# A change to a kernel

A Trainium2 kernel in raw Bass. Each change is traced through the code before it is run; then its result is given, and at the end why.

## The inputs

From the reference program:

~~~python
kernel_name = 'mk_conv_attn_hybrid_d2_conv_nchw128_r4_2dc75a'
~~~

The reference program's inputs, by name, type and shape:

~~~text
x: float32 [4, 32, 16, 16]
L0_conv_W_fc: float32 [32, 32]
L0_conv_b_fc: float32 [32]
L0_conv_gamma: float32 [32]
L0_conv_beta: float32 [32]
L1_ffn_sigma: float32 [16]
L1_ffn_phi: float32 [1024, 16]
L1_ffn_M_u: float32 [4, 3, 32, 32]
L1_ffn_M_phi_plus: float32 [4, 16, 32, 32]
L1_ffn_M_phi_minus: float32 [4, 16, 32, 32]
L1_ffn_log_weights: float32 [4]
L1_ffn_gumbel: float32 [4]
~~~

## The kernel

This version passes the check below.

~~~python
from contextlib import ExitStack
import numpy as np
import concourse.bass as bass
from concourse import mybir
ALU = mybir.AluOpType
ACT = mybir.ActivationFunctionType
F32 = mybir.dt.float32
F16 = mybir.dt.float16
I32 = mybir.dt.int32
AX_X = mybir.AxisListType.X
RMAX = bass.bass_isa.ReduceOp.max
B, C, T = 4, 32, 256
P = B * C
HT = T // 2
NX = 4
K = 16
NTAU = 3
PH = P // C
PA = P // C
NM = T // PH
NS = NM // PA
NG = 4
EG = C // NG
PAD = PH
BN_EPS = 1e-5
GN_EPS = 1e-5
LN_EPS = 1e-5
RADIUS2 = 16.0 ** 2
USCALE = 256.0
PTOP = 16.0
TINY = 1e-15
IDENT, CENTER, SAME_C, REP_K = (n * P for n in range(4))
SIGN = 4 * P
COL32 = SIGN + 2
BMASK = COL32 + B
NCONST = BMASK + B * 6
P_WT, P_BIAS, P_GAMMA, P_BETA, P_SIGMA, P_LOGW, P_GUMBEL = 0, P, P + 1, P + 2, P + 3, P + 4, P + 8
P_EXPERT = P_GUMBEL + NX
P_RANK = P_EXPERT + NX
NSMALL = P_RANK + NX
WARM_START, WARM_BN, WARM_Z, WARM_VAR = 7, 4, 4, 1
def stu_hybrid_kernel(nc, x, consts, small, mfilt, phi, mu, out):
    with ExitStack() as ctx:
        def sb(name, shape, dt=F32):
            return ctx.enter_context(nc.sbuf_tensor(name, shape, dt))
        sems = {}
        def sem(name):
            if name not in sems:
                sems[name] = ctx.enter_context(nc.semaphore("s_" + name))
            return sems[name]
        bank = [ctx.enter_context(nc.psum_tensor(f"bank{i}", [P, 512], F32)) for i in range(4)]
        quad = ctx.enter_context(nc.psum_tensor("quad", [P, 4, 512], F32))
        chainA, chainB, gbank = bank[0], bank[1], (bank[2][:, :], bank[3][:, :])
        x_sb = sb("x_sb", [P, T])
        cst = sb("cst", [P, NCONST])
        ident16 = sb("ident16", [P, P], F16)
        sml = sb("sml", [P, NSMALL])
        m_sb = sb("m_sb", [P, C * C])
        phi_sb = sb("phi_sb", [P, T])
        phis = sb("phis", [P, T])
        mu_sb = sb("mu_sb", [P, NX, C])
        mumix = sb("mumix", [P, NX, C])
        mtap = sb("mtap", [P, C])
        halfblk = sb("halfblk", [P, B, P], F16)
        hq = sb("hq", [P, 2, T], F16)
        busy = sb("busy", [P, 512], F16)
        spare = sb("spare", [P, 8])
        cover = sb("cover", [P, NX])
        mask0 = sb("mask0", [P, T + PH * PA])
        maskp = sb("maskp", [P, T])
        eps = sb("eps", [P, 4])
        lg = sb("lg", [P, 6 * NX])
        tiny = sb("tiny", [P, 32])
        wsum = sb("wsum", [P, 2, NX])
        rw = sb("rw", [P, P])
        amaxp = sb("amaxp", [P, 1])
        amaxm = sb("amaxm", [P, 2])
        rowmax = sb("rowmax", [P, 1])
        mumax = sb("mumax", [P, NX])
        gmaxp = sb("gmaxp", [P, 1])
        gmaxm = sb("gmaxm", [P, 2])
        mst = sb("mst", [P, C, C], F16)
        phst = sb("phst", [P, T], F16)
        gh = sb("gh", [P, NM, C], F16)
        gl = sb("gl", [P, NM, C], F16)
        g0 = sb("g0", [P, C])
        st = sb("st", [P, 8])
        h = sb("h", [P, T])
        blk = sb("blk", [P, B, T])
        hsq = sb("hsq", [P, T])
        thr = sb("thr", [P, 2, B])
        sqj = sb("sqj", [P, 2, T])
        hb = sb("hb", [P, T])
        hgraph = sb("hgraph", [P, B, 2, T])
        deg = sb("deg", [P, 2, B])
        rdeg = sb("rdeg", [P, 2, B])
        rdegb = sb("rdegb", [P, 2, B, C])
        rdegc = sb("rdegc", [P, T])
        xe = sb("xe", [P, 2, P])
        edgec = sb("edgec", [P, T])
        edget = sb("edget", [P, 2, B, C])
        conv = sb("conv", [P, T])
        bnst = sb("bnst", [P, B, 6])
        y = sb("y", [P, T])
        th = sb("th", [P, T])
        silu = sb("silu", [P, T])
        x1 = sb("x1", [P, T])
        wo = sb("wo", [P, T])
        xm = sb("xm", [P, T])
        sq = sb("sq", [P, T])
        std = sb("std", [P, 8])
        rstd = sb("rstd", [P, 8])
        rstdb = sb("rstdb", [P, 2, B, C])
        z = sb("z", [P, T])
        zt = sb("zt", [P, 2, B, C])
        e_sb = sb("e_sb", [P, B, 2, T])
        den = sb("den", [P, 2, B])
        o_sb = sb("o_sb", [P, T])
        t2 = sb("t2", [P, T])
        u32 = sb("u32", [P, T])
        u2 = sb("u2", [P, 2, PAD + T], F16)
        v2 = sb("v2", [P, 2, B, T], F16)
        yb = sb("yb", [P, B, T])
        res = sb("res", [P, T])
        ident = cst[:, IDENT:IDENT + P]
        logits, expl, soft, ranked, wts, onehot = (lg[:, n * NX:(n + 1) * NX] for n in range(6))
        lmax, lsum, smax, ws, sig, sc_m, isc, p2_m, sc_phi, p2_phi, lrec, bnd, fmax = \
            (tiny[:, n:n + 1] for n in range(13))
        mean, var, gstd, grstd = (st[:, n:n + 1] for n in range(4))
        bnaff = sb("bnaff", [P, 10])
        bstd, brstd, ba2, bb2, gamma2, beta2, nmean = (bnaff[:, n + 2:n + 3] for n in range(7))
        rs6 = sb("rs6", [P, 6])
        cs6 = sb("cs6", [P, 6])
        block = ctx.enter_context(nc.Block())
        mixbank = (gbank[0], quad[:, 1, :])
        gacc = (gbank[0], gbank[1], quad[:, 2, :], quad[:, 3, :])
        @block.sync
        def _(sp):
            sp.dma_start(x_sb[:, :], x).then_inc(sem("x_in"), 16)
            sp.dma_start(phi_sb[:, :], phi).then_inc(sem("phi_in"), 16)
            sp.dma_start(m_sb[:, :], mfilt).then_inc(sem("m_in"), 16)
            sp.dma_start(cst[:, :], consts).then_inc(sem("const_in"), 16)
            sp.dma_start(mu_sb[:, :, :], mu.rearrange("p (i f) -> p i f", i=NX)).then_inc(sem("mu_in"), 16)
            sp.wait_ge(sem("res"), 1)
            sp.dma_start(out, res[:, :]).then_inc(sem("out"), 16)
            sp.wait_ge(sem("out"), 16)
        @block.gpsimd
        def _(pool):
            step = [0]
            def link(ins):
                step[0] += 1
                ins.then_inc(sem("pool_step"), 1)
                pool.wait_ge(sem("pool_step"), step[0])
            link(pool.memset(halfblk[:, :, :], 0.0))
            for b in range(B):
                pool.memset(halfblk[32 * b:32 * b + 32, b, :], -0.5).then_inc(sem("halfblk"), 1)
            pool.wait_ge(sem("halfblk"), B)
            pool.memset(blk[:, :, :], 0.0).then_inc(sem("zero"), 1)
            pool.memset(u2[:, :, 0:PAD], 0.0).then_inc(sem("zero"), 1)
            pool.wait_ge(sem("amaxp"), 1)
            pool.wait_ge(sem("zero"), 2)
            pool.partition_all_reduce(gmaxp[:, :], amaxp[:, :], P, RMAX).then_inc(sem("gmaxp"), 1)
            pool.wait_ge(sem("small_in"), 16)
            pool.wait_ge(sem("h"), 1)
            pool.wait_ge(sem("gmaxp"), 1)
            pool.tensor_scalar(hb[:, :], h[:, :], sml[:, P_BIAS:P_BIAS + 1], 0.0, ALU.add, ALU.add)\
                .then_inc(sem("hb"), 1)
            pool.wait_ge(sem("const_in"), 16)
            pool.wait_ge(sem("scale_phi"), 1)
            pool.wait_ge(sem("hb"), 1)
            link(pool.tensor_scalar(phis[:, :], phi_sb[:, :], sc_phi, 0.0, ALU.mult, ALU.add))
            link(pool.tensor_tensor(phis[:, :].rearrange("p (m s) -> p m s", s=2),
                                    phis[:, :].rearrange("p (m s) -> p m s", s=2),
                                    cst[:, SIGN:SIGN + 2].unsqueeze(1).broadcast_to([P, HT, 2]), ALU.mult))
            link(pool.tensor_scalar(phst[:, :], phis[:, :], 1.0, 0.0, ALU.mult, ALU.add))
            for g in (1, 3):
                r = slice(32 * g, 32 * g + 32)
                pool.tensor_tensor(phst[r, :], phis[r, :], phst[r, :], ALU.subtract).then_inc(sem("phst"), 1)
            pool.wait_ge(sem("amaxm"), 2)
            pool.wait_ge(sem("phst"), 2)
            pool.partition_all_reduce(gmaxm[:, :], amaxm[:, :], P, RMAX).then_inc(sem("gmaxm"), 1)
            pool.wait_ge(sem("mu_in"), 16)
            pool.wait_ge(sem("wts"), 1)
            pool.wait_ge(sem("gmaxm"), 1)
            link(pool.tensor_tensor(mumix[:, :, :], mu_sb[:, :, :], wts.unsqueeze(2).broadcast_to([P, NX, C]),
                                    ALU.mult))
            link(pool.tensor_tensor(mumix[:, 0:2, :], mumix[:, 0:2, :], mumix[:, 2:4, :], ALU.add))
            link(pool.tensor_tensor(mtap[:, :], mumix[:, 0, :], mumix[:, 1, :], ALU.add))
            pool.wait_ge(sem("scale_m"), 1)
            link(pool.tensor_scalar(mtap[:, :], mtap[:, :], sc_m, 0.0, ALU.mult, ALU.add))
            link(pool.tensor_scalar(mtap[:, :], mtap[:, :], sc_phi, 0.0, ALU.mult, ALU.add))
            pool.wait_ge(sem("onehot"), 1)
            link(pool.tensor_scalar(cover[:, :], onehot, isc, 0.0, ALU.mult, ALU.add))
            for i in range(1, NX):
                link(pool.tensor_tensor(cover[:, i:i + 1], cover[:, i:i + 1], cover[:, i - 1:i], ALU.add))
            link(pool.memset(mask0[:, :], 0.0))
            for i in range(NX):
                lo = 0 if i == NX - 1 else T >> (i + 1)
                seg = mask0[:, lo:T >> i]
                pool.tensor_scalar(seg, seg, cover[:, i:i + 1], 0.0, ALU.add, ALU.add).then_inc(sem("mask"), 1)
            pool.wait_ge(sem("mask"), NX)
            for a in range(PA):
                r = slice(32 * a, 32 * a + 32)
                pool.tensor_scalar(maskp[r, :], mask0[r, PH * a:PH * a + T], 1.0, 0.0, ALU.mult, ALU.add)\
                    .then_inc(sem("mask"), 1)
            for q in range(NG):
                pool.wait_ge(sem(f"g_low{q}"), 1)
            pool.wait_ge(sem("mask"), NX + PA)
            link(pool.tensor_tensor(g0[:, :], gh[:, 0, :], gl[:, 0, :], ALU.add))
            link(pool.tensor_tensor(g0[:, :], g0[:, :], mtap[:, :], ALU.add))
            link(pool.tensor_scalar(gh[:, 0, :], g0[:, :], 1.0, 0.0, ALU.mult, ALU.add))
            pool.tensor_tensor(gl[:, 0, :], g0[:, :], gh[:, 0, :], ALU.subtract).then_inc(sem("g_ready"), 1)
        @block.scalar
        def _(act):
            act.dma_start(sml[:, :], small).then_inc(sem("small_in"), 16)
            loads = []
            def tables(func):
                loads.append(func)
                act.activation(spare[:, len(loads) - 1:len(loads)], eps[:, 0:1], func)
            def g_high(q):
                act.wait_ge(sem("g_psum"), q + 1)
                act.activation(gh[:, :, EG * q:EG * q + EG].rearrange("p m e -> p e m"),
                               gacc[q].rearrange("p (e m) -> p e m", e=EG), ACT.Copy)\
                   .then_inc(sem(f"g_high{q}"), 1)
            act.wait_ge(sem("eps"), 1)
            tables(ACT.Sqrt)
            act.wait_ge(sem("gn_mv"), 1)
            act.activation(gstd, var, ACT.Sqrt, bias=eps[:, 0:1]).then_inc(sem("gn_std"), 1)
            act.wait_ge(sem("small_in"), 16)
            act.activation(sig, sml[:, P_SIGMA:P_SIGMA + 1], ACT.Sqrt).then_inc(sem("sig"), 1)
            act.wait_ge(sem("sig"), 1)
            act.activation(sig, sig, ACT.Sqrt).then_inc(sem("sig"), 1)
            act.wait_ge(sem("h"), 1)
            act.activation(hq[:, 0, :], h[:, :], ACT.Square).then_inc(sem("hsq_high"), 1)
            act.activation(hsq[:, :], h[:, :], ACT.Square).then_inc(sem("hsq"), 1)
            act.wait_ge(sem("zero"), 1)
            for b in (2, 3):
                r = slice(32 * b, 32 * b + 32)
                act.activation(blk[r, b, :], h[r, :], ACT.Copy).then_inc(sem("blk_a"), 1)
            act.wait_ge(sem("logits"), 1)
            act.activation(expl, ranked, ACT.Exp, accum_out=lsum).then_inc(sem("expl"), 1)
            tables(ACT.Sqrt)
            act.wait_ge(sem("sqj_psum"), 1)
            act.activation(sqj[:, :, :], chainB[:, :].rearrange("p (b t) -> p b t", b=2), ACT.Copy, scale=-1.0)\
               .then_inc(sem("sqj"), 1)
            act.wait_ge(sem("xe_psum"), 1)
            act.activation(xe[:, :, :], gbank[1][:, 0:2 * P].rearrange("p (h f) -> p h f", h=2), ACT.Copy)\
               .then_inc(sem("xe"), 1)
            act.wait_ge(sem("const_in"), 16)
            act.activation(ident16[:, :], ident, ACT.Copy).then_inc(sem("ident16"), 1)
            act.wait_ge(sem("edge_psum"), 1)
            act.activation(edgec[:, :], chainA[:, 0:T], ACT.Copy).then_inc(sem("edgec"), 1)
            act.wait_ge(sem("rdegc_psum"), 1)
            act.activation(rdegc[:, :], chainA[:, 0:T], ACT.Copy).then_inc(sem("rdegc"), 1)
            for n in range(2):
                act.wait_ge(sem("mix_psum"), n + 1)
                act.activation(mst[:, 16 * n:16 * n + 16, :], mixbank[n].rearrange("p (e d) -> p e d", d=C),
                               ACT.Copy).then_inc(sem("mst_high"), 1)
            act.wait_ge(sem("bn_mv"), 1)
            act.activation(bstd, bnaff[:, 1:2], ACT.Sqrt, bias=eps[:, 1:2]).then_inc(sem("bn_std"), 1)
            tables(ACT.Exp)
            act.wait_ge(sem("halves"), 1)
            act.activation(th[:, :], conv[:, :], ACT.Tanh, scale=ba2, bias=bb2).then_inc(sem("th"), 1)
            tables(ACT.Sqrt)
            act.wait_ge(sem("xm_psum"), 1)
            act.activation(sq[:, :], quad[:, 0, 0:T], ACT.Square).then_inc(sem("sq"), 1)
            g_high(0)
            act.wait_ge(sem("var_psum"), 1)
            act.activation(std[:, :], chainA[:, T:T + 2 * B], ACT.Sqrt, bias=eps[:, 2:3]).then_inc(sem("std"), 1)
            tables(ACT.Exp)
            for b in (2, 3):
                act.wait_ge(sem("z"), 1)
                r = slice(32 * b, 32 * b + 32)
                act.activation(blk[r, b, :], z[r, :], ACT.Copy).then_inc(sem("blk_a"), 1)
            g_high(2)
            g_high(3)
            act.wait_ge(sem("zt_psum"), 1)
            act.activation(zt[:, :, :, :].rearrange("p h b c -> p (h b c)"), chainB[:, 0:T], ACT.Copy)\
               .then_inc(sem("zt"), 1)
            for b in range(B):
                act.wait_ge(sem("scores"), b + 1)
                for n in range(2):
                    act.activation(e_sb[:, b, n, :], quad[:, b, n * T:(n + 1) * T], ACT.Exp,
                                   accum_out=den[:, n, b:b + 1]).then_inc(sem("exp"), 1)
            act.wait_ge(sem("av"), 1)
            act.activation(o_sb[:, :], chainA[:, 0:T], ACT.Copy).then_inc(sem("o"), 1)
            tables(ACT.Sqrt)
            act.wait_ge(sem("xm_psum"), 2)
            act.activation(sq[:, :], quad[:, 0, 0:T], ACT.Square).then_inc(sem("sq"), 1)
            act.wait_ge(sem("var_psum"), 2)
            act.activation(std[:, :], chainA[:, T:T + 2 * B], ACT.Sqrt, bias=eps[:, 3:4], scale=USCALE ** -2)\
               .then_inc(sem("std"), 1)
            for bk in range(3):
                act.wait_ge(sem("v_psum"), bk + 1)
                act.activation(v2[:, bk // 2, 2 * (bk % 2):2 * (bk % 2) + 2, :],
                               quad[:, bk, :].rearrange("p (b t) -> p b t", b=2), ACT.Copy).then_inc(sem("v"), 1)
        @block.tensor
        def _(pe):
            def g_psum(n):
                pe.wait_ge(sem("phst"), 2)
                pe.wait_ge(sem("mst_low"), n // 2 + 1)
                for e in range(EG):
                    for q in range(PH):
                        mm = pe.matmul(gacc[n][32 * q:32 * q + 32, NM * e:NM * e + NM],
                                       mst[:, EG * n + e, :], phst[:, q:T:PH], start=True, stop=True)
                mm.then_inc(sem("g_psum"), 1)
            def keep_busy(dst, count):
                for _ in range(count):
                    pe.matmul(dst, busy[:, 0:P], busy[:, :], start=True, stop=True)
            def turn(dst, src, signal):
                for n in range(2):
                    mm = pe.transpose(dst[:, n * P:(n + 1) * P], src[:, n * P:(n + 1) * P], ident)
                mm.then_inc(sem(signal), 1)
            def turn_rows(dst, rows, signal):
                for n in range(2):
                    for b in range(B):
                        mm = pe.matmul(dst[32 * b:32 * b + 32, n * P:(n + 1) * P],
                                       rows[:, n * B + b:n * B + b + 1].broadcast_to([P, C]), ident,
                                       start=True, stop=True)
                mm.then_inc(sem(signal), 1)
            def gram(b, src, signal, nth):
                if nth == 0:
                    pe.wait_ge(sem("blk_v" if b < 2 else "blk_a"), b % 2 + 1)
                elif b == 1:
                    pe.wait_ge(sem("blk_v"), 3)
                else:
                    pe.wait_ge(sem("blk_a"), b + 1)
                    pe.wait_ge(sem(f"g_low{b}"), 1)
                for n in range(2):
                    mm = pe.matmul(quad[:, b, n * T:(n + 1) * T], blk[:, b, n * HT:(n + 1) * HT], src[:, :],
                                   start=True, stop=(nth == 1 or b >= 2))
                    if nth == 0 and b < 2:
                        if b == 0 and n == 0:
                            pe.wait_ge(sem("hsq_high"), 1)
                            pe.wait_ge(sem("hsq_low"), 1)
                            pe.wait_ge(sem("halfblk"), B)
                        for part in range(2):
                            mm = pe.matmul(quad[:, b, n * T:(n + 1) * T], halfblk[:, b, :], hq[:, part, :],
                                           start=False, stop=(part == 1))
                mm.then_inc(sem(signal), 1)
            def mix(n):
                pe.matmul(mixbank[n], rw[:, :], m_sb[:, 512 * n:512 * n + 512], start=True, stop=True)\
                  .then_inc(sem("mix_psum"), 1)
            def edge_sums(b):
                pe.wait_ge(sem("compare"), 2 * b + 2)
                for n in range(2):
                    mm = pe.matmul(chainA[32 * b:32 * b + 32, 0:T], xe[:, n, 32 * b:32 * b + 32], hgraph[:, b, n, :],
                                   start=(n == 0), stop=(n == 1))
                return mm
            pe.wait_ge(sem("busy"), 1)
            keep_busy(gbank[1], WARM_START)
            pe.wait_ge(sem("h"), 1)
            gram(0, h, "gram", 0)
            for n in range(2):
                for part in range(2):
                    mm = pe.matmul(gbank[0][:, n * B:(n + 1) * B], hq[:, part, n * HT:(n + 1) * HT],
                                   halfblk[:, :, 0], start=(part == 0), stop=(part == 1))
            mm.then_inc(sem("sqi_psum"), 1)
            gram(1, h, "gram", 0)
            for b in (2, 3):
                for part in range(2):
                    mm = pe.matmul(chainB[:, (b - 2) * T:(b - 1) * T], halfblk[:, b, :], hq[:, part, :],
                                   start=(part == 0), stop=(part == 1))
            mm.then_inc(sem("sqj_psum"), 1)
            gram(2, h, "gram", 0)
            pe.wait_ge(sem("small_in"), 16)
            for n in range(2):
                mm = pe.matmul(gbank[1][:, n * P:(n + 1) * P], h[:, n * HT:(n + 1) * HT], sml[:, P_WT:P_WT + P],
                               start=True, stop=True)
            mm.then_inc(sem("xe_psum"), 1)
            gram(3, h, "gram", 0)
            pe.wait_ge(sem("xe"), 1)
            for b in range(B):
                mm = edge_sums(b)
            mm.then_inc(sem("edge_psum"), 1)
            pe.wait_ge(sem("const_in"), 16)
            pe.wait_ge(sem("edgec"), 1)
            turn(chainB, edgec, "edget_psum")
            pe.wait_ge(sem("rdeg"), 1)
            turn_rows(chainA, rdeg[:, :, :].rearrange("p h b -> p (h b)"), "rdegc_psum")
            pe.wait_ge(sem("edget"), 1)
            for n in range(2):
                for b in range(B):
                    mm = pe.matmul(quad[32 * b:32 * b + 32, 0, 0:T], edget[:, n, b, :], hgraph[:, b, n, :],
                                   start=(n == 0), stop=(n == 1))
            mm.then_inc(sem("vert_psum"), 1)
            pe.wait_ge(sem("m_in"), 16)
            pe.wait_ge(sem("rw"), 1)
            pe.wait_ge(sem("thr"), 1)
            mix(0)
            mix(1)
            pe.wait_ge(sem("bnst"), 1)
            pe.matmul(chainB[:, 0:B * 6], cst[:, SAME_C:SAME_C + P], bnst[:, :, :].rearrange("p b s -> p (b s)"),
                      start=True, stop=True).then_inc(sem("bn_psum"), 1)
            g_psum(0)
            g_psum(1)
            pe.wait_ge(sem("vert"), 1)
            pe.matmul(quad[:, 0, 0:T], cst[:, CENTER:CENTER + P], x_sb[:, :], start=True, stop=False)
            pe.wait_ge(sem("bn_mv"), 1)
            keep_busy(chainB[:, :], WARM_BN)
            pe.wait_ge(sem("silu"), 1)
            pe.matmul(quad[:, 0, 0:T], cst[:, CENTER:CENTER + P], silu[:, :], start=False, stop=True)\
              .then_inc(sem("xm_psum"), 1)
            g_psum(2)
            def variance(n_th):
                pe.wait_ge(sem("sq"), n_th)
                for n in range(2):
                    mm = pe.matmul(chainA[:, T + n * B:T + (n + 1) * B], sq[:, n * P:(n + 1) * P], cst[:, COL32:COL32 + B],
                                   start=True, stop=True)
                mm.then_inc(sem("var_psum"), 1)
            variance(1)
            g_psum(3)
            pe.wait_ge(sem("rstd"), 1)
            turn_rows(chainA, rstd, "rstdc_psum")
            keep_busy(chainB[:, :], WARM_Z)
            pe.wait_ge(sem("z"), 1)
            for n in range(2):
                mm = pe.matmul(quad[:, 0, n * T:(n + 1) * T], z[0:C, n * HT:(n + 1) * HT], z[0:C, :],
                               start=True, stop=True)
            mm.then_inc(sem("scores"), 1)
            turn(chainB, z, "zt_psum")
            for b in range(1, B):
                gram(b, z, "scores", 1)
            pe.wait_ge(sem("zt"), 1)
            for b in range(B):
                pe.wait_ge(sem("exp"), 2 * b + 2)
                for n in range(2):
                    mm = pe.matmul(chainA[32 * b:32 * b + 32, 0:T], zt[:, n, b, :], e_sb[:, b, n, :],
                                   start=(n == 0), stop=(n == 1))
            mm.then_inc(sem("av"), 1)
            pe.wait_ge(sem("rstd"), 2)
            turn_rows(chainB, rstd, "rden_psum")
            pe.wait_ge(sem("x1"), 1)
            pe.matmul(quad[:, 0, 0:T], cst[:, CENTER:CENTER + P], x1[:, :], start=True, stop=False)
            pe.wait_ge(sem("wo"), 1)
            pe.matmul(quad[:, 0, 0:T], cst[:, CENTER:CENTER + P], wo[:, :], start=False, stop=True)\
              .then_inc(sem("xm_psum"), 1)
            variance(2)
            pe.wait_ge(sem("t2"), 1)
            pe.matmul(chainB[:, 0:T], ident, t2[:, :], start=True, stop=False, skip_group_check=True)
            pe.wait_ge(sem("g_low1"), 1)
            keep_busy(gbank[1], WARM_VAR)
            pe.wait_ge(sem("rstd"), 3)
            turn_rows(chainA, rstd, "rstdc_psum")
            pe.wait_ge(sem("ident16"), 1)
            pe.wait_ge(sem("zero"), 2)
            pe.wait_ge(sem("xm"), 2)
            def to_phases(part, signal):
                pe.wait_ge(sem(signal), 1)
                for b in range(B):
                    for q in range(PH):
                        mm = pe.matmul(quad[32 * q:32 * q + 32, 2 * part + b // 2, (b % 2) * T:(b % 2) * T + T],
                                       ident16[:, 32 * b:32 * b + 32], u2[:, part, PAD - q:PAD - q + T],
                                       start=True, stop=True)
                    if b % 2:
                        mm.then_inc(sem("v_psum"), 1)
            def convolve(pair, g, part, first=False, last=False):
                acc = gbank[pair].rearrange("p (b t) -> p b t", b=2)
                for s in range(NS):
                    lag = PH * PA * s
                    mm = pe.matmul(acc[:, :, lag:T], g[:, PA * s:PA * s + PA, :].rearrange("p a e -> p (a e)"),
                                   v2[:, part, 2 * pair:2 * pair + 2, 0:T - lag],
                                   start=(first and s == 0), stop=(last and s == NS - 1), skip_group_check=True)
                if last:
                    mm.then_inc(sem("stu_psum"), 1)
            to_phases(0, "u_high")
            pe.wait_ge(sem("g_ready"), 1)
            pe.wait_ge(sem("v"), 1)
            convolve(0, gl, 0, first=True)
            to_phases(1, "u_low")
            convolve(0, gh, 0)
            pe.wait_ge(sem("v"), 3)
            convolve(0, gh, 1, last=True)
            convolve(1, gl, 0, first=True)
            convolve(1, gh, 0)
            pe.wait_ge(sem("v_last"), 1)
            convolve(1, gh, 1, last=True)
            for a in range(PA):
                for b in range(B):
                    if a == 0 and b % 2 == 0:
                        pe.wait_ge(sem("stu"), b // 2 + 1)
                    mm = pe.matmul(chainB[32 * b:32 * b + 32, PH * a:T], ident[:, 32 * a:32 * a + 32],
                                   yb[:, b, 0:T - PH * a], start=False, stop=(a == PA - 1), skip_group_check=True)
            mm.then_inc(sem("back"), 1)
        @block.vector
        def _(dve):
            step = [0]
            def link(ins):
                step[0] += 1
                ins.then_inc(sem("dve_step"), 1)
                dve.wait_ge(sem("dve_step"), step[0])
            def mark(ins):
                step[0] += 1
                ins.then_inc(sem("dve_step"), 1)
            def settle():
                dve.wait_ge(sem("dve_step"), step[0])
            def g_low(q):
                dve.wait_ge(sem(f"g_high{q}"), 1)
                dve.tensor_tensor(gl[:, :, EG * q:EG * q + EG].rearrange("p m e -> p e m"),
                                  gacc[q].rearrange("p (e m) -> p e m", e=EG),
                                  gh[:, :, EG * q:EG * q + EG].rearrange("p m e -> p e m"),
                                  ALU.subtract).then_inc(sem(f"g_low{q}"), 1)
            def g_high1():
                dve.wait_ge(sem("g_psum"), 2)
                dve.tensor_copy(gh[:, :, EG:2 * EG].rearrange("p m e -> p e m"),
                                gacc[1].rearrange("p (e m) -> p e m", e=EG)).then_inc(sem("g_high1"), 1)
            def mst_low(n):
                dve.wait_ge(sem("mst_high"), n + 1)
                lower = mst[P // 2:P, 16 * n:16 * n + 16, :].rearrange("p e d -> p (e d)")
                dve.tensor_tensor(lower, mixbank[n][P // 2:P, :], lower, ALU.subtract).then_inc(sem("mst_low"), 1)
            def block_of(b, src):
                r = slice(32 * b, 32 * b + 32)
                dve.tensor_copy(blk[r, b, :], src[r, :]).then_inc(sem("blk_v"), 1)
            for n, v in enumerate((GN_EPS, BN_EPS, LN_EPS, LN_EPS * USCALE ** -2)):
                ins = dve.memset(eps[:, n:n + 1], v)
            ins.then_inc(sem("eps"), 1)
            dve.memset(busy[:, :], 1.0).then_inc(sem("busy"), 1)
            dve.wait_ge(sem("x_in"), 16)
            link(dve.bn_stats(rs6[:, :], x_sb[:, :]))
            dve.bn_aggr(st[:, 0:2], rs6[:, :]).then_inc(sem("gn_mv"), 1)
            dve.wait_ge(sem("phi_in"), 16)
            dve.tensor_reduce(amaxp[:, :], phi_sb[:, :], AX_X, ALU.max, apply_absolute_value=True)\
               .then_inc(sem("amaxp"), 1)
            dve.wait_ge(sem("gn_std"), 1)
            link(dve.reciprocal(grstd, gstd))
            dve.tensor_scalar(h[:, :], x_sb[:, :], mean, grstd, ALU.subtract, ALU.mult).then_inc(sem("h"), 1)
            dve.wait_ge(sem("h"), 1)
            dve.wait_ge(sem("zero"), 1)
            block_of(0, h)
            dve.wait_ge(sem("small_in"), 16)
            mark(dve.tensor_tensor(logits, sml[:, P_LOGW:P_LOGW + NX], sml[:, P_GUMBEL:P_GUMBEL + NX], ALU.add))
            dve.wait_ge(sem("hsq"), 1)
            dve.wait_ge(sem("hsq_high"), 1)
            dve.tensor_tensor(hq[:, 1, :], hsq[:, :], hq[:, 0, :], ALU.subtract).then_inc(sem("hsq_low"), 1)
            settle()
            mark(dve.reduce_max(lmax, logits, AX_X))
            block_of(1, h)
            settle()
            dve.tensor_scalar(ranked, logits, lmax, None, ALU.subtract).then_inc(sem("logits"), 1)
            dve.wait_ge(sem("m_in"), 16)
            mark(dve.tensor_reduce(rowmax[:, :], m_sb[:, :], AX_X, ALU.max, apply_absolute_value=True))
            dve.wait_ge(sem("mu_in"), 16)
            mark(dve.tensor_reduce(mumax[:, :], mu_sb[:, :, :], AX_X, ALU.max, apply_absolute_value=True))
            dve.wait_ge(sem("gmaxp"), 1)
            mark(dve.tensor_scalar(bnd, gmaxp[:, :], TINY, None, ALU.max))
            dve.wait_ge(sem("sqi_psum"), 1)
            dve.tensor_scalar(thr[:, :, :].rearrange("p h b -> p (h b)"), gbank[0][:, 0:2 * B], -1.0, -RADIUS2 / 2,
                              ALU.mult, ALU.add).then_inc(sem("thr"), 1)
            settle()
            mark(dve.tensor_scalar(p2_phi.bitcast(I32), bnd.bitcast(I32), 0x7F800000, None, ALU.bitwise_and))
            def compare(b, n):
                dve.wait_ge(sem("gram"), b + 1)
                if b < 2:
                    ins = dve.tensor_scalar(hgraph[:, b, n, :], quad[:, b, n * T:(n + 1) * T], thr[:, n, b:b + 1],
                                            0.0, ALU.is_gt, ALU.add, accum_out=deg[:, n, b:b + 1])
                else:
                    dve.wait_ge(sem("sqj"), 1)
                    ins = dve.scalar_tensor_tensor(out=hgraph[:, b, n, :], in0=quad[:, b, n * T:(n + 1) * T],
                                                   scalar=thr[:, n, b:b + 1], in1=sqj[:, b - 2, :],
                                                   op0=ALU.subtract, op1=ALU.is_gt, accum_out=deg[:, n, b:b + 1])
                ins.then_inc(sem("compare"), 1)
            dve.wait_ge(sem("thr"), 1)
            compare(0, 0)
            settle()
            mark(dve.reciprocal(sc_phi, p2_phi))
            dve.wait_ge(sem("expl"), 1)
            mark(dve.reciprocal(lrec, lsum))
            compare(0, 1)
            settle()
            dve.tensor_scalar(sc_phi, sc_phi, PTOP / 2, None, ALU.mult).then_inc(sem("scale_phi"), 1)
            mark(dve.tensor_scalar(soft, expl, lrec, None, ALU.mult))
            settle()
            mark(dve.reduce_max(smax, soft, AX_X))
            compare(1, 0)
            settle()
            mark(dve.scalar_tensor_tensor(out=ranked, in0=soft, scalar=smax, in1=sml[:, P_RANK:P_RANK + NX],
                                          op0=ALU.is_equal, op1=ALU.mult))
            compare(1, 1)
            settle()
            mark(dve.reduce_max(fmax, ranked, AX_X))
            compare(2, 0)
            settle()
            dve.tensor_scalar(onehot, ranked, fmax, None, ALU.is_equal).then_inc(sem("onehot"), 1)
            mark(dve.scalar_tensor_tensor(out=wts, in0=ranked, scalar=fmax, in1=soft,
                                          op0=ALU.is_equal, op1=ALU.subtract))
            compare(2, 1)
            settle()
            dve.tensor_tensor(wts, wts, soft, ALU.add).then_inc(sem("wts"), 1)
            compare(3, 0)
            dve.wait_ge(sem("wts"), 1)
            dve.wait_ge(sem("sig"), 2)
            settle()
            mark(dve.scalar_tensor_tensor(out=wsum[:, 0, :], in0=wts, scalar=sig, in1=sml[:, P_EXPERT:P_EXPERT + NX],
                                          op0=ALU.mult, op1=ALU.mult, accum_out=ws))
            dve.scalar_tensor_tensor(out=wsum[:, 1, :], in0=wts, scalar=1.0, in1=mumax[:, :],
                                     op0=ALU.mult, op1=ALU.mult, accum_out=amaxm[:, 1:2]).then_inc(sem("amaxm"), 1)
            compare(3, 1)
            settle()
            dve.tensor_tensor(amaxm[:, 0:1], rowmax[:, :], ws, ALU.mult).then_inc(sem("amaxm"), 1)
            dve.wait_ge(sem("compare"), 2 * B)
            dve.reciprocal(rdeg[:, :, :], deg[:, :, :]).then_inc(sem("rdeg"), 1)
            dve.wait_ge(sem("gmaxm"), 1)
            link(dve.tensor_tensor(bnd, gmaxm[:, 1:2], sc_phi, ALU.mult))
            link(dve.scalar_tensor_tensor(out=bnd, in0=bnd, scalar=1.0 / (16.0 * PTOP), in1=gmaxm[:, 0:1],
                                          op0=ALU.mult, op1=ALU.max))
            link(dve.tensor_scalar(bnd, bnd, TINY, None, ALU.max))
            link(dve.tensor_scalar(p2_m.bitcast(I32), bnd.bitcast(I32), 0x7F800000, None, ALU.bitwise_and))
            mark(dve.reciprocal(sc_m, p2_m))
            dve.wait_ge(sem("rdeg"), 1)
            dve.wait_ge(sem("edget_psum"), 1)
            dve.tensor_tensor(edget[:, :, :, :], chainB[:, 0:T].rearrange("p (h b c) -> p h b c", h=2, b=B),
                              rdeg[:, :, :].unsqueeze(3).broadcast_to([P, 2, B, C]), ALU.mult)\
               .then_inc(sem("edget"), 1)
            settle()
            mark(dve.tensor_scalar(sc_m, sc_m, PTOP / 2, None, ALU.mult))
            mark(dve.tensor_tensor(isc, p2_m, p2_phi, ALU.mult))
            settle()
            mark(dve.tensor_tensor(ws, ws, sc_m, ALU.mult))
            dve.tensor_scalar(isc, isc, 4.0 / PTOP ** 2 / USCALE, None, ALU.mult).then_inc(sem("scale_m"), 1)
            settle()
            dve.wait_ge(sem("const_in"), 16)
            dve.tensor_scalar(rw[:, :], cst[:, REP_K:REP_K + P], ws, None, ALU.mult).then_inc(sem("rw"), 1)
            dve.wait_ge(sem("vert_psum"), 1)
            dve.wait_ge(sem("rdegc"), 1)
            dve.tensor_tensor(conv[:, :], quad[:, 0, 0:T], rdegc[:, :], ALU.mult).then_inc(sem("vert"), 1)
            dve.wait_ge(sem("vert"), 1)
            dve.wait_ge(sem("hb"), 1)
            link(dve.tensor_tensor(conv[:, :], conv[:, :], hb[:, :], ALU.add))
            link(dve.bn_stats(cs6[:, :], conv[:, :]))
            dve.tensor_tensor(bnst[:, :, :], cst[:, BMASK:BMASK + B * 6].rearrange("p (b s) -> p b s", b=B),
                              cs6[:, :].unsqueeze(1).broadcast_to([P, B, 6]), ALU.mult).then_inc(sem("bnst"), 1)
            dve.wait_ge(sem("bn_psum"), 1)
            dve.bn_aggr(bnaff[:, 0:2], chainB[:, 0:B * 6]).then_inc(sem("bn_mv"), 1)
            mst_low(0)
            mark(dve.tensor_scalar(gamma2, sml[:, P_GAMMA:P_GAMMA + 1], 0.5, None, ALU.mult))
            mark(dve.tensor_scalar(beta2, sml[:, P_BETA:P_BETA + 1], 0.5, None, ALU.mult))
            dve.wait_ge(sem("bn_mv"), 1)
            mark(dve.tensor_scalar(nmean, bnaff[:, 0:1], -1.0, None, ALU.mult))
            dve.wait_ge(sem("bn_std"), 1)
            link(dve.reciprocal(brstd, bstd))
            link(dve.tensor_tensor(ba2, brstd, gamma2, ALU.mult))
            dve.scalar_tensor_tensor(out=bb2, in0=ba2, scalar=nmean, in1=beta2, op0=ALU.mult, op1=ALU.add)\
               .then_inc(sem("halves"), 1)
            dve.wait_ge(sem("halves"), 1)
            dve.tensor_scalar(y[:, :], conv[:, :], ba2, bb2, ALU.mult, ALU.add).then_inc(sem("y"), 1)
            mst_low(1)
            dve.wait_ge(sem("y"), 1)
            dve.wait_ge(sem("th"), 1)
            dve.scalar_tensor_tensor(out=silu[:, :], in0=th[:, :], scalar=1.0, in1=y[:, :],
                                     op0=ALU.add, op1=ALU.mult).then_inc(sem("silu"), 1)
            dve.wait_ge(sem("silu"), 1)
            dve.tensor_tensor(x1[:, :], silu[:, :], x_sb[:, :], ALU.add).then_inc(sem("x1"), 1)
            g_high1()
            dve.wait_ge(sem("sq"), 1)
            dve.tensor_copy(xm[:, :], quad[:, 0, 0:T]).then_inc(sem("xm"), 1)
            g_low(1)
            dve.wait_ge(sem("std"), 1)
            dve.reciprocal(rstd[:, :], std[:, :]).then_inc(sem("rstd"), 1)
            g_low(0)
            dve.wait_ge(sem("xm"), 1)
            dve.wait_ge(sem("rstdc_psum"), 1)
            dve.tensor_tensor(z[:, :], xm[:, :], chainA[:, 0:T], ALU.mult).then_inc(sem("z"), 1)
            dve.wait_ge(sem("z"), 1)
            block_of(1, z)
            g_low(2)
            g_low(3)
            dve.wait_ge(sem("exp"), 2 * B)
            dve.reciprocal(rstd[:, :], den[:, :, :].rearrange("p h b -> p (h b)")).then_inc(sem("rstd"), 1)
            dve.wait_ge(sem("o"), 1)
            dve.wait_ge(sem("rden_psum"), 1)
            dve.tensor_tensor(wo[:, :], chainB[:, 0:T], o_sb[:, :], ALU.mult).then_inc(sem("wo"), 1)
            dve.wait_ge(sem("wo"), 1)
            dve.tensor_tensor(t2[:, :], wo[:, :], x1[:, :], ALU.add).then_inc(sem("t2"), 1)
            dve.wait_ge(sem("sq"), 2)
            dve.tensor_copy(xm[:, :], quad[:, 0, 0:T]).then_inc(sem("xm"), 1)
            dve.wait_ge(sem("std"), 2)
            dve.reciprocal(rstd[:, :], std[:, :]).then_inc(sem("rstd"), 1)
            dve.wait_ge(sem("xm"), 2)
            dve.wait_ge(sem("rstdc_psum"), 2)
            uh, ul = (u2[:, n, PAD:PAD + T] for n in range(2))
            dve.tensor_tensor(uh, xm[:, :], chainA[:, 0:T], ALU.mult).then_inc(sem("u_high"), 1)
            link(dve.tensor_tensor(u32[:, :], xm[:, :], chainA[:, 0:T], ALU.mult))
            dve.tensor_tensor(ul, u32[:, :], uh, ALU.subtract).then_inc(sem("u_low"), 1)
            dve.wait_ge(sem("v_psum"), 4)
            dve.tensor_copy(v2[:, 1, 2:4, :], quad[:, 3, :].rearrange("p (b t) -> p b t", b=2))\
               .then_inc(sem("v_last"), 1)
            dve.wait_ge(sem("mask"), NX + PA)
            for pair in range(2):
                dve.wait_ge(sem("stu_psum"), pair + 1)
                dve.tensor_tensor(yb[:, 2 * pair:2 * pair + 2, :], gbank[pair].rearrange("p (b t) -> p b t", b=2),
                                  maskp[:, :].unsqueeze(1).broadcast_to([P, 2, T]), ALU.mult).then_inc(sem("stu"), 1)
            dve.wait_ge(sem("back"), 1)
            dve.tensor_copy(res[:, :], chainB[:, 0:T]).then_inc(sem("res"), 1)
def constants():
    p = np.arange(P)
    group, chan = p // C, p % C
    same_group = group[:, None] == group[None, :]
    same_chan = chan[:, None] == chan[None, :]
    k = p % K
    minus = (p // K) % 2
    c = np.zeros((P, NCONST))
    c[:, IDENT:IDENT + P] = np.eye(P)
    c[:, CENTER:CENTER + P] = (same_chan - 1.0 / C) * same_group
    c[:, SAME_C:SAME_C + P] = same_chan
    c[:, REP_K:REP_K + P] = (k[:, None] == k[None, :]) & (minus[:, None] == minus[None, :])
    c[:, SIGN] = 1.0
    c[:, SIGN + 1] = 1.0 - 2.0 * minus
    c[:, COL32:COL32 + B] = (group[:, None] == np.arange(B)) / C
    c[:, BMASK:BMASK + B * 6] = np.repeat(group[:, None] == np.arange(B), 6, axis=1)
    return c.astype(np.float32)
def kernel(x, L0_conv_W_fc, L0_conv_b_fc, L0_conv_gamma, L0_conv_beta, L1_ffn_sigma, L1_ffn_phi, L1_ffn_M_u,
           L1_ffn_M_phi_plus, L1_ffn_M_phi_minus, L1_ffn_log_weights, L1_ffn_gumbel):
    import concourse.bacc as bacc
    from concourse.bass_utils import run_bass_kernel_spmd
    as_np = np.asarray
    small = np.zeros((P, NSMALL), np.float32)
    for b in range(B):
        small[32 * b:32 * b + 32, P_WT + 32 * b:P_WT + 32 * b + 32] = as_np(L0_conv_W_fc).T
    small[:, P_BIAS] = np.tile(as_np(L0_conv_b_fc), B)
    small[:, P_GAMMA] = np.tile(as_np(L0_conv_gamma), B)
    small[:, P_BETA] = np.tile(as_np(L0_conv_beta), B)
    small[:, P_SIGMA] = np.tile(as_np(L1_ffn_sigma), P // K)
    small[:, P_LOGW:P_LOGW + NX] = as_np(L1_ffn_log_weights)
    small[:, P_GUMBEL:P_GUMBEL + NX] = as_np(L1_ffn_gumbel)
    small[:, P_EXPERT:P_EXPERT + NX] = np.repeat(np.eye(NX), P // NX, axis=0)
    small[:, P_RANK:P_RANK + NX] = np.arange(NX, 0, -1)
    mfilt = np.stack([as_np(L1_ffn_M_phi_plus), as_np(L1_ffn_M_phi_minus)], 1).transpose(0, 1, 2, 4, 3).reshape(P, C * C)
    phi4 = np.tile(as_np(L1_ffn_phi)[:T].T, (P // K, 1))
    mu = as_np(L1_ffn_M_u)
    mu4 = np.zeros((PH, C, NX, C), np.float32)
    mu4[:NTAU] = mu.transpose(1, 2, 0, 3)
    ins = {
        "in_x": np.ascontiguousarray(as_np(x)).reshape(P, T),
        "in_consts": constants(),
        "in_small": small,
        "in_mfilt": np.ascontiguousarray(mfilt),
        "in_phi": np.ascontiguousarray(phi4),
        "in_mu": mu4.reshape(P, NX * C),
    }
    nc = bacc.Bacc("TRN2", target_bir_lowering=False, num_devices=1)
    aps = [nc.dram_tensor(n, a.shape, mybir.dt.from_np(a.dtype), kind="ExternalInput").ap() for n, a in ins.items()]
    out = nc.dram_tensor("out", (P, T), F32, kind="ExternalOutput").ap()
    stu_hybrid_kernel(nc, *aps, out)
    r = run_bass_kernel_spmd(nc, [ins], core_ids=[0])
    return r.results[0]["out"].reshape(B, C, 16, 16)
~~~

## The check

Each version is built for the chip and then run in the instruction-level simulator with its race detector on. The run must end, and the outputs must be finite and agree with the reference within bounds. A version can fail by a data race, a semaphore race, a deadlock, NaN or inf, wrong values, a read of memory that it has not written, or a refusal by the build. The simulator fills memory that was never written with NaN and refuses most reads of bytes that still belong to an earlier tile.

## Change 1, to the kernel above

~~~diff
--- before.py
+++ after.py
@@ -114,7 +114,7 @@
         z = sb("z", [P, T])
         zt = sb("zt", [P, 2, B, C])
         e_sb = sb("e_sb", [P, B, 2, T])
-        den = sb("den", [P, 2, B])
+        den = sb("den", [P, 2])
         o_sb = sb("o_sb", [P, T])
         t2 = sb("t2", [P, T])
         u32 = sb("u32", [P, T])
@@ -268,10 +268,6 @@
             act.wait_ge(sem("var_psum"), 1)
             act.activation(std[:, :], chainA[:, T:T + 2 * B], ACT.Sqrt, bias=eps[:, 2:3]).then_inc(sem("std"), 1)
             tables(ACT.Exp)
-            for b in (2, 3):
-                act.wait_ge(sem("z"), 1)
-                r = slice(32 * b, 32 * b + 32)
-                act.activation(blk[r, b, :], z[r, :], ACT.Copy).then_inc(sem("blk_a"), 1)
             g_high(2)
             g_high(3)
             act.wait_ge(sem("zt_psum"), 1)
@@ -279,9 +275,13 @@
                .then_inc(sem("zt"), 1)
             for b in range(B):
                 act.wait_ge(sem("scores"), b + 1)
-                for n in range(2):
-                    act.activation(e_sb[:, b, n, :], quad[:, b, n * T:(n + 1) * T], ACT.Exp,
-                                   accum_out=den[:, n, b:b + 1]).then_inc(sem("exp"), 1)
+                if b < B - 1:
+                    act.activation(e_sb[:, b, :, :].rearrange("p h t -> p (h t)"), quad[:, b, :], ACT.Exp)\
+                       .then_inc(sem("exp"), 2)
+                else:
+                    for n in range(2):
+                        act.activation(e_sb[:, b, n, :], quad[:, b, n * T:(n + 1) * T], ACT.Exp,
+                                       accum_out=den[:, n:n + 1]).then_inc(sem("exp"), 1)
             act.wait_ge(sem("av"), 1)
             act.activation(o_sb[:, :], chainA[:, 0:T], ACT.Copy).then_inc(sem("o"), 1)
             tables(ACT.Sqrt)
@@ -338,6 +338,14 @@
                             mm = pe.matmul(quad[:, b, n * T:(n + 1) * T], halfblk[:, b, :], hq[:, part, :],
                                            start=False, stop=(part == 1))
                 mm.then_inc(sem(signal), 1)
+            def scores(first):
+                for n in range(2):
+                    for b in (first, first + 1):
+                        r = slice(32 * b, 32 * b + 32)
+                        mm = pe.matmul(quad[:, b, n * T:(n + 1) * T], z[r, n * HT:(n + 1) * HT], z[r, :],
+                                       start=True, stop=True)
+                        if n:
+                            mm.then_inc(sem("scores"), 1)
             def mix(n):
                 pe.matmul(mixbank[n], rw[:, :], m_sb[:, 512 * n:512 * n + 512], start=True, stop=True)\
                   .then_inc(sem("mix_psum"), 1)
@@ -414,21 +422,26 @@
             turn_rows(chainA, rstd, "rstdc_psum")
             keep_busy(chainB[:, :], WARM_Z)
             pe.wait_ge(sem("z"), 1)
-            for n in range(2):
-                mm = pe.matmul(quad[:, 0, n * T:(n + 1) * T], z[0:C, n * HT:(n + 1) * HT], z[0:C, :],
-                               start=True, stop=True)
-            mm.then_inc(sem("scores"), 1)
+            scores(0)
             turn(chainB, z, "zt_psum")
-            for b in range(1, B):
-                gram(b, z, "scores", 1)
+            pe.wait_ge(sem("g_low2"), 1)
+            pe.wait_ge(sem("g_low3"), 1)
+            scores(2)
             pe.wait_ge(sem("zt"), 1)
             for b in range(B):
                 pe.wait_ge(sem("exp"), 2 * b + 2)
                 for n in range(2):
                     mm = pe.matmul(chainA[32 * b:32 * b + 32, 0:T], zt[:, n, b, :], e_sb[:, b, n, :],
                                    start=(n == 0), stop=(n == 1))
+                if b < B - 1:
+                    for m in range(2):
+                        for n in range(2):
+                            dd = pe.matmul(chainA[:, T + m * B + b:T + m * B + b + 1],
+                                           e_sb[:, b, n, m * HT:(m + 1) * HT], cst[:, SIGN:SIGN + 1],
+                                           start=(n == 0), stop=(n == 1))
+                    dd.then_inc(sem("den"), 1)
             mm.then_inc(sem("av"), 1)
-            pe.wait_ge(sem("rstd"), 2)
+            pe.wait_ge(sem("rden"), 2)
             turn_rows(chainB, rstd, "rden_psum")
             pe.wait_ge(sem("x1"), 1)
             pe.matmul(quad[:, 0, 0:T], cst[:, CENTER:CENTER + P], x1[:, :], start=True, stop=False)
@@ -440,7 +453,7 @@
             pe.matmul(chainB[:, 0:T], ident, t2[:, :], start=True, stop=False, skip_group_check=True)
             pe.wait_ge(sem("g_low1"), 1)
             keep_busy(gbank[1], WARM_VAR)
-            pe.wait_ge(sem("rstd"), 3)
+            pe.wait_ge(sem("rstd"), 2)
             turn_rows(chainA, rstd, "rstdc_psum")
             pe.wait_ge(sem("ident16"), 1)
             pe.wait_ge(sem("zero"), 2)
@@ -518,9 +531,6 @@
             dve.wait_ge(sem("x_in"), 16)
             link(dve.bn_stats(rs6[:, :], x_sb[:, :]))
             dve.bn_aggr(st[:, 0:2], rs6[:, :]).then_inc(sem("gn_mv"), 1)
-            dve.wait_ge(sem("phi_in"), 16)
-            dve.tensor_reduce(amaxp[:, :], phi_sb[:, :], AX_X, ALU.max, apply_absolute_value=True)\
-               .then_inc(sem("amaxp"), 1)
             dve.wait_ge(sem("gn_std"), 1)
             link(dve.reciprocal(grstd, gstd))
             dve.tensor_scalar(h[:, :], x_sb[:, :], mean, grstd, ALU.subtract, ALU.mult).then_inc(sem("h"), 1)
@@ -537,6 +547,9 @@
             block_of(1, h)
             settle()
             dve.tensor_scalar(ranked, logits, lmax, None, ALU.subtract).then_inc(sem("logits"), 1)
+            dve.wait_ge(sem("phi_in"), 16)
+            dve.tensor_reduce(amaxp[:, :], phi_sb[:, :], AX_X, ALU.max, apply_absolute_value=True)\
+               .then_inc(sem("amaxp"), 1)
             dve.wait_ge(sem("m_in"), 16)
             mark(dve.tensor_reduce(rowmax[:, :], m_sb[:, :], AX_X, ALU.max, apply_absolute_value=True))
             dve.wait_ge(sem("mu_in"), 16)
@@ -629,11 +642,12 @@
             link(dve.bn_stats(cs6[:, :], conv[:, :]))
             dve.tensor_tensor(bnst[:, :, :], cst[:, BMASK:BMASK + B * 6].rearrange("p (b s) -> p b s", b=B),
                               cs6[:, :].unsqueeze(1).broadcast_to([P, B, 6]), ALU.mult).then_inc(sem("bnst"), 1)
+            mst_low(0)
             dve.wait_ge(sem("bn_psum"), 1)
             dve.bn_aggr(bnaff[:, 0:2], chainB[:, 0:B * 6]).then_inc(sem("bn_mv"), 1)
-            mst_low(0)
             mark(dve.tensor_scalar(gamma2, sml[:, P_GAMMA:P_GAMMA + 1], 0.5, None, ALU.mult))
             mark(dve.tensor_scalar(beta2, sml[:, P_BETA:P_BETA + 1], 0.5, None, ALU.mult))
+            mst_low(1)
             dve.wait_ge(sem("bn_mv"), 1)
             mark(dve.tensor_scalar(nmean, bnaff[:, 0:1], -1.0, None, ALU.mult))
             dve.wait_ge(sem("bn_std"), 1)
@@ -643,7 +657,6 @@
                .then_inc(sem("halves"), 1)
             dve.wait_ge(sem("halves"), 1)
             dve.tensor_scalar(y[:, :], conv[:, :], ba2, bb2, ALU.mult, ALU.add).then_inc(sem("y"), 1)
-            mst_low(1)
             dve.wait_ge(sem("y"), 1)
             dve.wait_ge(sem("th"), 1)
             dve.scalar_tensor_tensor(out=silu[:, :], in0=th[:, :], scalar=1.0, in1=y[:, :],
@@ -660,12 +673,15 @@
             dve.wait_ge(sem("xm"), 1)
             dve.wait_ge(sem("rstdc_psum"), 1)
             dve.tensor_tensor(z[:, :], xm[:, :], chainA[:, 0:T], ALU.mult).then_inc(sem("z"), 1)
-            dve.wait_ge(sem("z"), 1)
-            block_of(1, z)
             g_low(2)
             g_low(3)
+            rs3 = rstd[:, :].rearrange("p (h b) -> p h b", b=B)
+            dve.wait_ge(sem("rstdc_psum"), 1)
+            dve.wait_ge(sem("den"), B - 1)
+            dve.reciprocal(rs3[:, :, 0:B - 1], chainA[:, T:T + 2 * B].rearrange("p (h b) -> p h b", b=B)[:, :, 0:B - 1])\
+               .then_inc(sem("rden"), 1)
             dve.wait_ge(sem("exp"), 2 * B)
-            dve.reciprocal(rstd[:, :], den[:, :, :].rearrange("p h b -> p (h b)")).then_inc(sem("rstd"), 1)
+            dve.reciprocal(rs3[:, :, B - 1:B], den[:, :].unsqueeze(2)).then_inc(sem("rden"), 1)
             dve.wait_ge(sem("o"), 1)
             dve.wait_ge(sem("rden_psum"), 1)
             dve.tensor_tensor(wo[:, :], chainB[:, 0:T], o_sb[:, :], ALU.mult).then_inc(sem("wo"), 1)
~~~

### Trace

1. Hunks in order.
   - `den` shrinks from `[P, 2, B]` to `[P, 2]`.
   - ACT loses its two `blk` copies of `z` (`blk_a`).
   - ACT exp: for b = 0..2 one ACTIVATE over all of `quad[:, b, :]`, `exp` += 2; for b = 3 two halves with `accum_out=den[:, n:n + 1]`.
   - PE gains `scores(first)`, reading `z[r, ...]` directly into banks `quad[:, b]`.
   - PE calls `scores(0)`, the turn, then waits for `g_low2` and `g_low3`, then `scores(2)`.
   - PE den matmuls go into `chainA[:, T + m*B + b]`, semaphore `den`; PE waits `rden` >= 2, later `rstd` >= 2.
   - DVE: `amaxp` moves after `logits`; `mst_low(0)` and `mst_low(1)` move earlier; `block_of(1, z)` goes.
   - DVE: a reciprocal reads `chainA[:, T:T + 2*B]` after `den` >= 3, another reads `den`; both increment `rden`.

2. `amaxp` move. Could it close a cycle? Pool waits for `amaxp` only after the `zero` memsets. What DVE needs from other engines and the loads before the new place is `x_in`, `gn_std`, `zero` >= 1, `hsq`, `hsq_high` and `small_in`, and none of these sits behind Pool's `amaxp` wait. DVE's own wait on `gmaxp` still follows. No cycle.

3. `mst_low` moves. `mst_low(0)` needs `mst_high` >= 1, and `mst_low(1)` needs 2. ACT produces both straight after `mix_psum`, before its `bn_mv` wait, and PE issues `mix(0)` and `mix(1)` before it waits for `bnst`. Neither needs `bn_mv`. `g_psum` still sees 1 then 2. This closes.

4. `scores`. For first = 0 the order is (n0,b0), (n0,b1), (n1,b0), (n1,b1). Operands start at partitions 0 and 32, then 64 and 96 for first = 2, all legal row-tile starts. Do different row tiles meet in one bank? b selects the bank, so no. `scores` goes 1, 2, 3, 4; the Trainium skill's tensor-engine page states that matmuls complete in program order, so `scores` >= b + 1 implies both halves of b.

5. Who last used these banks? Bank 0 was read by ACT's `sq` and DVE's `xm`; `z` follows both. Bank 1 was `mixbank[1]`, read by ACT and then by `mst_low(1)`, for which `g_psum(2)` waited with `mst_low` >= 2. Banks 2 and 3 are `gacc[2]` and `gacc[3]`: `g_low2` and `g_low3` each follow their `g_high`, and PE waits for both. Could this wait hang? DVE runs `g_low(2)` and `g_low(3)` right after `z`; ACT runs `g_high(2)` and `g_high(3)` before its `zt_psum` wait. No cycle. The removed `blk_v` and `blk_a` waits guarded only `blk`, which is no longer read here, and `z` >= 1 covers the direct reads.

6. `exp` counts. Values after b = 0, 1, 2 are 2, 4, 6, then 7 and 8. PE waits `2 * b + 2`: 2, 4, 6, 8. DVE waits 8. All increments come from ACT, so no second source can meet a wait. Increments of 2 keep the counts consistent; nothing printed shows a refusal of them.

7. Den values. The lhsT `e_sb[:, b, n, m*HT:(m+1)*HT]` is [128, 128], and the rhs is `cst[:, SIGN:SIGN + 1]`, set to 1.0 by `c[:, SIGN] = 1.0`. The output is the column sum for t = 128m + p, over n = 0, 1. The scores are z^T z, symmetric, so this equals the row sum. Column `T + m*B + b` matches `rows[:, n * B + b]` in `turn_rows`. Values agree.

8. Accumulation flags in `chainA`. The av pair of b ends before den's m = 0 pair starts; that ends before m = 1, and that before the next b. No group is open when another clears the bits, and cleared bits keep their data. Sums survive.

9. `rstd` writes. `rs3[:, :, 0:3]` is written after `rstdc_psum` >= 1, so PE's earlier reading of `rstd` is over. The second reciprocal writes `rs3[:, :, 3:4]` from `den[:, :].unsqueeze(2)`, shape [P, 2, 1]. PE waits `rden` >= 2. The renumbered `rstd` >= 2 matches two remaining increments. These agree.

10. DVE's new read of `chainA`. The lines are `dve.wait_ge(sem("den"), B - 1)` and then `dve.reciprocal(rs3[:, :, 0:B - 1], chainA[:, T:T + 2 * B]...)`, reading the bank on all 128 partitions. Is PE finished with that bank? `den` reaches 3 after b = 2's last den matmul. PE then goes to b = 3: it waits `exp` >= 8 and writes `chainA[96:128, 0:T]` with two matmuls. The columns differ (0..255 against 256..263), but the bank is the same 2 KiB and quadrant 3 is shared.

11. Does anything order these two? PE's wait for b = 3 is on `exp`, which only ACT increments; ACT's exps for b = 3 wait on `scores` >= 4, not on DVE. PE's wait for `rden` comes after the b = 3 matmuls. DVE's reciprocal waits on `rstdc_psum` and `den` only; its wait for `exp` >= 8 comes after it. Neither side waits for the other. The pair is unordered in both directions.

12. Do they meet in time? ACT computes b = 3's exps while PE does b = 2's av and den matmuls. When `den` becomes 3, `exp` may well be at 8, and PE then goes straight to its b = 3 av matmul as DVE starts. The skill's PSUM page says that a TensorE write and a VectorE read on one bank and quadrant collide, even at disjoint columns, and that the guard must be by bank and quadrant.

13. A second exposure. ACT's `o_sb` copy reads `chainA[:, 0:T]` after `av`, which also does not depend on the reciprocal. Two reads by different engines in one bank and quadrant count as a collision too. This one is less likely in time.

14. Is such sharing normal here? Elsewhere the accesses are kept apart by bank: `dve.wait_ge(sem("sq"), 1)` precedes the `xm` copy though both only read `quad[:, 0]`; `mix` waits for `thr`; `turn_rows` into `chainA` follows `rstd`. Step 10 is the place where that discipline breaks.

15. Weighing. Shapes, counts, values and the absence of cycles hold. The fault is the unordered DVE read of `chainA` against PE's b = 3 av writes, with the `o_sb` read behind it. By bytes alone the accesses are disjoint, which leaves some chance of passing if only bytes were compared. The forecast is a PSUM bank conflict reported as a race.

Verdict before the run: it fails with a data race (chance of passing: 17 in 100).

### Result

The version failed with a data race.

~~~text
PsumBankConflict: PSUM bank conflict (core 0): DVE READ(bank0) and the earlier PE WRITE(bank0) both use PSUM bank 0, partitions 96-127, and nothing orders them: the earlier instruction is PE instruction #240 and engine DVE is only synchronized with PE instructions through #238.
Prior Instruction I-498 :  PE Matmult out=[dt.float32@bank0_set+49152:[[512, 32], [1, 256]]] in=[dt.float32@e_sb_set+1792:[[2048, 128], [1, 256]], dt.float32@zt_set+224:[[256, 128], [1, 32]]] start_tensor_calc=False stop_tensor_calc=True tile_size=(128, 32) tile_position=(0, 96)  update:S[s_av]++1
Current Instruction I-845 : DVE Reciprocal wait:S[s_den]>=3 out=[dt.float32@rstd_set:[[8, 128], [4, 2], [1, 3]]] in=[dt.float32@bank0_set+256:[[512, 128], [4, 2], [1, 3]]]  update:S[s_rden]++1
~~~

## Trying a fix

Steps 10 to 12 found this fault. PE #240 is the n = 1 av matmul of b = 3: offset 49152 is partition 96. The reciprocal's `s_den` >= 3 covers PE only through #238, the last den matmul. PE must wait for `rden` >= 1 before b = 3, which also orders step 13's read.

~~~diff
--- before.py
+++ after.py
@@ -431,4 +431,6 @@
             for b in range(B):
                 pe.wait_ge(sem("exp"), 2 * b + 2)
+                if b == B - 1:
+                    pe.wait_ge(sem("rden"), 1)
                 for n in range(2):
                     mm = pe.matmul(chainA[32 * b:32 * b + 32, 0:T], zt[:, n, b, :], e_sb[:, b, n, :],
~~~

The first reciprocal then ends before PE writes `chainA` for b = 3, and ACT's `o_sb` copy follows through `av`. The reciprocal needs only `rstdc_psum` and `den`, both signalled earlier by PE, so no cycle forms. The second `rden` increment comes later from the same engine, as with `exp`. The two reciprocals write disjoint columns of `rstd`. The remaining risk is a later fault that the stopped run had not reached. Chance of passing: 90 in 100.

The patched version passed the check.

The run confirms that `rden` >= 1 before b = 3's matmuls removes the conflict; the patched version was not run on a chip. This cures the fault and also orders the `o_sb` read. It gives up the overlap of the first reciprocal with those two matmuls. The forecast's "needs only `rstdc_psum` and `den`" is false: DVE's queue also puts `g_low(2)` and `g_low(3)` first, which wait for ACT's `g_high2` and `g_high3`. Still no cycle forms.

## Why change 1 failed

The deciding rule is in the message and the skill's PSUM page: a TensorE write and a VectorE read must not share a bank and quadrant at once, even at disjoint columns. The passing kernel took its sums from `den` in SBUF, so DVE did not read `chainA` while PE's av matmuls were writing it.

On a chip, overlap would raise `PSUM_COLLISION` and could give wrong data, by that page; whether the two meet in time was not run.

The trace in hindsight. The forecast was right, and for the real cause. Steps 10 and 11 decided it: the shared bank, then the lack of a wait in either direction.

Step 10 has one false detail: "256..263". The read takes `[:, :, 0:B - 1]` of each group of four, so columns 256 to 258 and 260 to 262, as the message's [4, 2], [1, 3] shows. The conclusion stands, since columns do not matter.

Step 12's timing rested on a guess; the check needed only the missing order. Step 15's doubt about a comparison by bytes alone is settled: bank and partitions are compared. Step 13's `o_sb` read was also unordered in the failing version, though not reported. In the patched version it follows the reciprocal through `rden`, b = 3's matmuls and `av`.

To carry over. When a reduction is moved into spare columns of a PSUM bank that an unfinished matmul loop still writes, check that the reader waits for the loop's last write to that bank and quadrant, or that the loop's later writes wait for the reader. Any other engine's access to that bank and quadrant, a read included, needs an order with the reader as well.
